# A change to a kernel

A Trainium2 kernel in raw Bass. Each change is traced through the code before it is run; then its result is given, and at the end why.

## The inputs

The reference program's inputs, by name, type and shape:

~~~text
x: float32 [1, 128, 256, 256]
L0_conv_ln_w: float32 [128, 256, 256]
L0_conv_ln_b: float32 [128, 256, 256]
L0_conv_wq: float32 [256, 128]
L0_conv_wk: float32 [256, 128]
L0_conv_wv: float32 [256, 128]
L0_conv_wb: float32 [4, 128]
L0_conv_wg_w: float32 [256, 128]
L0_conv_wg_b: float32 [256]
L0_conv_wrep_w: float32 [128, 256]
L0_conv_wrep_b: float32 [128]
L1_conv_pair_repr: float32 [1, 256, 256, 128]
L1_conv_gate_proj: float32 [256, 256]
L1_conv_qkv_proj: float32 [256, 768]
L1_conv_out_proj: float32 [256, 256]
L1_conv_bias_proj: float32 [128, 8]
~~~

## The kernel

This version passes the check below. Parts that the changes do not touch are left out, as marked.

~~~python
import concourse.bass as bass
from concourse import mybir
from contextlib import ExitStack
F32 = mybir.dt.float32
F32R = mybir.dt.float32r
ALU = mybir.AluOpType
ACT = mybir.ActivationFunctionType
AX = mybir.AxisListType
P = 128
C0 = 128
W = 256
KC = W // P
GROUP = 8
NG = W // GROUP
NH0, D0 = 4, 64
NH1, D1 = 8, 32
EPS = 1e-5
HC = 2
def wait(engine, sem, value):
    if not (isinstance(value, int) and value <= 0):
        engine.wait_ge(sem, value)
# ... lines 22 to 25 left out
def loop_ends_peeled(engine, count, body):
    body(0, True, False)
    with engine.Fori(1, count - 1) as t:
        body(t, False, False)
    body(count - 1, False, True)
class Chain:
    def __init__(self, engine, sem):
        self.engine, self.sem, self.count = engine, sem, 0
# ... lines 34 to 37 left out
def matmul_split(nc, out, left, right, start=True, stop=True):
    (lh, ll), (rh, rl) = left, right
    nc.tensor.matmul(out, lh, rh, start=start, stop=False)
    nc.tensor.matmul(out, lh, rl, start=False, stop=False)
    return nc.tensor.matmul(out, ll, rh, start=False, stop=stop)
def prepare_weights(nc, m, a):
    with ExitStack() as ctx:
        sem = lambda name: ctx.enter_context(nc.semaphore(name))
        sb = lambda name, shape: ctx.enter_context(nc.sbuf_tensor(name, shape, F32))
# ... lines 47 to 54 left out
        w_gate1, w_qkv1, w_out1 = sb("gate1_raw", [P, HC, 256]), sb("qkv1_raw", [P, HC, 768]), sb("out1_raw", [P, HC, 256])
# ... lines 56 to 63 left out
        def _(sp):
# ... lines 65 to 76 left out
            sp.dma_start(wb[0:NH0, :], a["wb"]).then_inc(wb_loaded, 16)
# ... lines 78 to 81 left out
        def _(pool):
            nc.gpsimd.memset(m.ident[:], 0.0).then_inc(ident_step, 1)
# ... lines 84 to 87 left out
        def _(dve):
# ... lines 89 to 93 left out
            chain = Chain(dve, step)
            def split(parts, whole):
                chain(nc.vector.tensor_copy(parts[0][:], whole))
                chain(nc.vector.tensor_tensor(parts[1][:], whole, parts[0][:].bitcast(F32), ALU.subtract))
            nc.vector.tensor_scalar(m.wg_b_half[:], wgb[:], 0.5, None, ALU.mult)
            for c in range(HC):
                for j in range(HC):
# ... lines 101 to 111 stand in the diff
            nc.vector.tensor_copy(wv_t[:], m.psum[1][:, 0:256])
            nc.vector.tensor_copy(wg_t[:], m.psum[1][:, 256:512])
            nc.vector.tensor_scalar(m.wrep_t[:], m.psum[2][:, 0:256].rearrange("p (a o) -> p a o", a=HC), 0.5, None, ALU.mult)
            chain(nc.vector.tensor_copy(m.wb_t[:], m.psum[2][:, 256:288]))
# ... lines 116 to 119 left out
        def _(pe):
# ... lines 121 to 132 left out
            nc.tensor.transpose(m.psum[2][:, 256:288], wb[:], m.ident[0:32, 0:32]).then_inc(turned, 1)
def group_statistics(nc, m, tag, source, with_layer_norm):
    ROWS, TILES = 32, W // 32
    with ExitStack() as ctx:
        sem = lambda name: ctx.enter_context(nc.semaphore(f"{tag}_{name}"))
        sb = lambda name, shape: ctx.enter_context(nc.sbuf_tensor(f"{tag}_{name}", shape, F32))
# ... lines 139 to 153 left out
        def _(sp):
            def body(t):
                for i in range(2):
                    wait(sp, tile_read, 2 * t + i - 1)
                    sp.dma_start(tiles[i], source[:, bass.ds(ROWS * (2 * t + i), ROWS), :]).then_inc(tile_loaded[i], 16)
            loop_first_peeled(sp, TILES // 2, body)
        @block.vector
        def _(dve):
# ... lines 162 to 171 left out
            chain = Chain(dve, step)
# ... lines 173 to 213 left out
ROWS_B = 16
# ... lines 215 to 222 left out
        last = nc.tensor.matmul(banks[g % 2][32 * c:32 * c + 32, :], weights, rows[:, 2 * g:2 * g + 2, :].rearrange("p r c -> p (r c)"),
                                start=True, stop=True, tile_position=(0, 32 * c))
    return last
def project_image_bias(nc, m, x, ln_w, ln_b, scratch):
    with ExitStack() as ctx:
        sem = lambda name: ctx.enter_context(nc.semaphore(f"ib_{name}"))
        size = ROWS_B * W
        view = lambda i: m.stage[:, i * size:(i + 1) * size].rearrange("p (r c) -> p r c", c=W)
        xt, wt, bt = [view(0), view(1)], [view(2), view(3)], [view(4), view(5)]
# ... lines 232 to 238 left out
        def _(sp):
            def load(tile, i):
                rows = bass.ds(ROWS_B * tile, ROWS_B)
# ... lines 242 to 250 left out
            def body(t, first, last):
                for i in range(2):
                    store(2 * t + i, i)
                    if not last:
                        load(2 * t + i + 2, i)
# ... lines 256 to 262 left out
        def _(dve):
            def body(t):
# ... lines 265 to 274 left out
        def _(pool):
            def body(t):
                for i in range(2):
                    pool.wait_ge(scaled, 2 * t + i + 1)
                    nc.gpsimd.tensor_tensor(xt[i], xt[i], wt[i], ALU.mult).then_inc(weighted, 1)
            loop_first_peeled(pool, TILES_B // 2, body)
        @block.tensor
        def _(pe):
            def body(t):
                for i in range(2):
                    tile = 2 * t + i
                    pe.wait_ge(ready, tile + 1)
                    wait(pe, evacuated, tile - 1)
                    project_heads(nc, m, m.psum[2 * i:2 * i + 2], m.wb_t[:], xt[i]).then_inc(projected, 1)
            loop_first_peeled(pe, TILES_B // 2, body)
        @block.scalar
        def _(act):
            def body(t):
# ... lines 293 to 300 left out
def project_pair_bias(nc, m, pair, scratch):
    with ExitStack() as ctx:
        sem = lambda name: ctx.enter_context(nc.semaphore(f"pb_{name}"))
# ... lines 304 to 309 left out
        bank = lambda j: m.psum[4 + j % 4]
# ... lines 311 to 313 left out
        def _(sp):
# ... lines 315 to 322 left out
            def body(t, first, last):
                for i in range(2):
                    store(2 * t + i, i)
                    if not last:
                        load(2 * t + i + 2, i)
# ... lines 328 to 334 left out
        def _(pe):
# ... lines 336 to 340 left out
            def body(t, first, last):
# ... lines 342 to 354 left out
        def copies(engine, copy, own, parity):
            def body(t):
                for i in range(2):
                    tile = 2 * t + i
                    wait(engine, projected, tile - 1)
# ... lines 360 to 366 left out
        def evacuate(tile, i, uses):
# ... lines 368 to 370 left out
            wait(nc.scalar, stored[i], 64 * uses)
            view = evac[i][:].rearrange("p (b n) -> p b n", b=2)
            nc.scalar.activation(view[:, 0, :], m.psum[2 * i][:], ACT.Copy)
            nc.scalar.activation(view[:, 1, :], m.psum[2 * i + 1][:], ACT.Copy).then_inc(evacuated, 1)
        @block.scalar
        def _(act):
            body = copies(act, lambda out, in_: nc.scalar.activation(out, in_, ACT.Copy), copied_act, 0)
            loop_first_peeled(act, TILES_B // 2, body)
            evacuate(TILES_B - 1, 1, TILES_B // 2 - 1)
        @block.vector
        def _(dve):
# ... lines 382 to 387 stand in the diff
        sb = lambda name, shape: ctx.enter_context(nc.sbuf_tensor(f"l0_{name}", shape, F32))
        xt = sb("x", [P, BUFS, TILE, W])
        wt = sb("ln_w", [P, BUFS, TILE, W])
        bt = sb("ln_b", [P, BUFS, TILE, W])
        sb_pair = lambda name, shape: [ctx.enter_context(nc.sbuf_tensor(f"l0_{name}_{part}", shape, F32R)) for part in ("high", "low")]
        xf = sb("xf", [P, 2, W])
        xn = sb_pair("xn", [P, 4, W])
        qk = sb_pair("qk", [P, 2, NH0, W])
        probs = sb("probs", [P, NH0, KC, W])
# ... lines 397 to 401 left out
        neg_max = sb("neg_max", [P, NH0, KC])
# ... lines 403 to 405 left out
        b_s, b_t, b_av, b_out = m.psum[2:4], m.psum[4:6], m.psum[6], m.psum[7]
        loaded = [sem(f"loaded{i}") for i in range(BUFS)]
        y_stored = [sem(f"y_stored{i}") for i in range(2)]
        (xn_step, xn_ready, qa_mm, qb_mm, v_mm, g_mm, qa_high, qb_high, qa_ready, qb_ready, v_ready, g_ready, s_mm, s_ready, exp_ready, inv_ready,
         p_ready, t_mm, t_act, t_dve, av_mm, o_ready, out_mm, y_ready) = (sem(n) for n in (
            "xn_step", "xn_ready", "qa_mm", "qb_mm", "v_mm", "g_mm", "qa_high", "qb_high", "qa_ready", "qb_ready", "v_ready", "g_ready", "s_mm", "s_ready",
            "exp_ready", "inv_ready", "p_ready", "t_mm", "t_act", "t_dve", "av_mm", "o_ready", "out_mm", "y_ready"))
        block = ctx.enter_context(nc.Block())
# ... lines 414 to 420 stand in the diff
            def load(tile, i):
                at = bass.ds(TILE * tile, TILE)
                sp.dma_start(xt[:, i], x[:, at, :]).then_inc(loaded[i], 16)
                sp.dma_start(wt[:, i], ln_w[:, at, :]).then_inc(loaded[i], 16)
# ... lines 425 to 427 left out
            def body(t, first, last):
                for i in range(BUFS):
                    tile = BUFS * t + i
                    sp.wait_ge(y_ready, TILE * (tile + 1))
                    sp.dma_start(x1[:, bass.ds(TILE * tile, TILE), :], y[:, i % 2]).then_inc(y_stored[i % 2], 16)
                    if not last:
                        load(tile + BUFS, i)
# ... lines 435 to 438 left out
        def _(pool):
            def divide(n, h):
                pool.wait_ge(inv_ready, n + 1)
                pool.nop(nofuse=True)
                for c in range(KC):
                    last = nc.gpsimd.tensor_scalar(probs[:, h, c], probs[:, h, c], inv[:, h, c:c + 1], 1.0, ALU.mult, ALU.mult)
                last.then_inc(p_ready, 1)
            def normalise_ahead(t, k, part):
# ... lines 447 to 449 left out
                if part == 0:
                    if j == 0:
                        pool.wait_ge(loaded[i], 48 * (tt + 1))
                    nc.gpsimd.tensor_tensor(whole, xt[:, i, j], m.mean[:], ALU.subtract).then_inc(xn_step, 1)
                    return
                pool.wait_ge(xn_step, 5 * r + part)
                if part == 1:
                    nc.gpsimd.tensor_tensor(whole, whole, m.rstd[:], ALU.mult).then_inc(xn_step, 1)
                elif part == 2:
                    nc.gpsimd.tensor_tensor(whole, whole, wt[:, i, j], ALU.mult).then_inc(xn_step, 1)
                elif part == 3:
                    nc.gpsimd.tensor_tensor(whole, whole, bt[:, i, j], ALU.add).then_inc(xn_step, 1)
                elif part == 4:
                    wait(pool, s_mm, NH0 * (r - 3))
                    pool.nop(nofuse=True)
# ... lines 465 to 485 stand in the diff
                bank, done, free = ((b_qa, qa_mm, v_ready), (b_qb, qb_mm, g_ready))[half]
                pe.wait_ge(xn_ready, r + 1)
                wait(pe, free, r)
                for j in range(2):
                    last = matmul_split(nc, bank[:, j * W:(j + 1) * W], [w[:, 2 * half + j, :] for w in m.wqk], [x_[:, k % 4] for x_ in xn])
                last.then_inc(done, 1)
            def values(r, k):
                pe.wait_ge(qa_ready, r + 1)
                for c in range(KC):
                    last = matmul_split(nc, b_qa[:, c * W:(c + 1) * W], [x_[:, k % 4, c * P:(c + 1) * P] for x_ in xn], [w[:] for w in m.wv_t])
                last.then_inc(v_mm, 1)
            def gates(r, k):
                pe.wait_ge(qb_ready, r + 1)
                for c in range(HC):
                    last = matmul_split(nc, b_qb[:, c * W:(c + 1) * W], [w[:, c * P:(c + 1) * P] for w in m.wg_t], [x_[:, k % 4] for x_ in xn])
                last.then_inc(g_mm, 1)
            def scores(r, k, h):
                n = NH0 * r + h
                pe.wait_ge(qa_ready if h < 2 else qb_ready, r + 1)
                wait(pe, s_ready, n - 1)
                for c in range(KC):
                    last = matmul_split(nc, b_s[h % 2][:, c * W:(c + 1) * W], [q[:, k % 2, h, c * P:(c + 1) * P] for q in qk], [x_[:, k % 4] for x_ in xn])
                last.then_inc(s_mm, 1)
            def transposes(r, h):
                n = NH0 * r + h
                pe.wait_ge(p_ready, n + 1)
                wait(pe, (t_act, t_dve)[h % 2], 2 * r + h // 2)
# ... lines 513 to 515 left out
                last.then_inc(t_mm, 1)
            def attend(r, k, pair):
                pe.wait_ge(t_act, 2 * r + pair + 1)
                pe.wait_ge(t_dve, 2 * r + pair + 1)
                pe.wait_ge(v_ready, r + 1)
                wait(pe, o_ready, r)
# ... lines 522 to 526 left out
                last.then_inc(av_mm, 1)
            def project_out(r, k):
                pe.wait_ge(o_ready, r + 1)
                wait(pe, y_ready, r)
                for c in range(HC):
                    last = nc.tensor.matmul(b_out[:, 0:W], m.wrep_t[:, c, :], o[:, k % 2, c], start=c == 0, stop=c == HC - 1)
                last.then_inc(out_mm, 1)
            queries(0, 0, 0)
# ... lines 535 to 565 stand in the diff
        @block.scalar
        def _(act):
            def exponents(n, h):
                act.wait_ge(s_ready, n + 1)
                for c in range(KC):
                    last = nc.scalar.activation(probs[:, h, c], probs[:, h, c], ACT.Exp, bias=neg_max[:, h, c:c + 1], scale=-1.0,
                                                accum_out=total[:, h, c:c + 1])
                last.then_inc(exp_ready, 1)
            def queries_high(r, k, half):
                bank, done, high = ((b_qa, qa_mm, qa_high), (b_qb, qb_mm, qb_high))[half]
                act.wait_ge(done, r + 1)
                nc.scalar.activation(qk[0][:, k % 2, 2 * half:2 * half + 2], bank[:].rearrange("p (h c) -> p h c", h=2), ACT.Copy).then_inc(high, 1)
            def values_out(r, k):
                act.wait_ge(v_mm, r + 1)
                nc.scalar.activation(v[:, k % 2], b_qa[:].rearrange("p (h c) -> p h c", h=2), ACT.Copy).then_inc(v_ready, 1)
            def gates_out(r, k):
                act.wait_ge(g_mm, r + 1)
                for c in range(HC):
                    last = nc.scalar.activation(gate[:, k % 2, c], b_qb[:, c * W:(c + 1) * W], ACT.Tanh, bias=m.wg_b_half[:, c:c + 1], scale=0.5)
                last.then_inc(g_ready, 1)
            def transposed_out(n, h):
                act.wait_ge(t_mm, n + 1)
                nc.scalar.activation(probs_t[:, h], b_t[0][:].rearrange("p (a c) -> p a c", a=KC), ACT.Copy).then_inc(t_act, 1)
            queries_high(0, 0, 0)
# ... lines 590 to 612 stand in the diff
            def biased(n, h):
                dve.wait_ge(s_mm, n + 1)
                dve.nop(nofuse=True)
                for c in range(KC):
                    last = nc.vector.tensor_tensor_reduce(out=probs[:, h, c], in0=b_s[h % 2][:, c * W:(c + 1) * W], in1=m.bias0[:, c, h], scale=-1.0,
                                                          scalar=3.0e38, op0=ALU.add, op1=ALU.min, accum_out=neg_max[:, h, c:c + 1])
                last.then_inc(s_ready, 1)
            def inverse(n, h):
                dve.wait_ge(exp_ready, n + 1)
                nc.vector.reciprocal(inv[:, h], total[:, h]).then_inc(inv_ready, 1)
            def queries_low(r, k, half):
                bank, high, ready = ((b_qa, qa_high, qa_ready), (b_qb, qb_high, qb_ready))[half]
                at = (slice(None), k % 2, slice(2 * half, 2 * half + 2))
                dve.wait_ge(high, r + 1)
                nc.vector.tensor_tensor(qk[1][at], bank[:].rearrange("p (h c) -> p h c", h=2), qk[0][at].bitcast(F32), ALU.subtract).then_inc(ready, 1)
            def transposed_out(n, h):
                dve.wait_ge(t_mm, n + 1)
                nc.vector.tensor_copy(probs_t[:, h], b_t[1][:].rearrange("p (a c) -> p a c", a=KC)).then_inc(t_dve, 1)
            def gated(r, k):
                dve.wait_ge(av_mm, 2 * r + 2)
                dve.wait_ge(g_ready, r + 1)
                nc.vector.scalar_tensor_tensor(out=o[:, k % 2], in0=gate[:, k % 2], scalar=1.0, in1=b_av[:].rearrange("p (a c) -> p a c", a=HC),
                                               op0=ALU.add, op1=ALU.mult).then_inc(o_ready, 1)
            def residual(t, k):
# ... lines 637 to 639 left out
                dve.wait_ge(out_mm, r + 1)
                if j == 0:
                    wait(dve, y_stored[i % 2], 16 * (BUFS // 2 * tt + i // 2))
                nc.vector.scalar_tensor_tensor(out=y[:, i % 2, j], in0=b_out[:, 0:W], scalar=m.wrep_b[:], in1=xt[:, i, j],
# ... lines 644 to 678 stand in the diff
    UNROLL, LOOK = 4, 3
    BY_DVE = (3,)
    BY_POOL = (1, 4, 6)
    STACK_DMAS = 5
    with ExitStack() as ctx:
        sem = lambda name: ctx.enter_context(nc.semaphore(f"l1_{name}"))
        sb = lambda name, shape, dt=F32: ctx.enter_context(nc.sbuf_tensor(f"l1_{name}", shape, dt))
        xt = sb("x", [P, UNROLL, KC, W])
        xf = sb("xf", [P, HC, W])
        xn = [sb("xn_high", [P, HC, W], F32R), sb("xn_low", [P, HC, W], F32R)]
        qk = [sb("qk_high", [P, 2, HC, W], F32R), sb("qk_low", [P, 2, HC, W], F32R)]
        stack = sb("stack", [3 * D1, 2, 4, 2, HC, W], F32R)
        probs = sb("probs", [P, 4, KC, W])
        probs_t = sb("probs_t", [P, NH1, KC, W])
# ... lines 693 to 715 stand in the diff
        BY_ACT = tuple(h for h in range(NH1) if h not in BY_DVE)
        NOT_POOL = tuple(h for h in range(NH1) if h not in BY_POOL)
        def wait_copied(engine, s, h):
            if h in BY_DVE:
                wait(engine, t_dve, count(s, h, BY_DVE))
            else:
                wait(engine, t_act, count(s, h, BY_ACT))
        def sequences(engine, sequence):
            def body(t, first, last):
                for k in range(UNROLL):
                    sequence(t, k, first and k == 0, UNROLL - 1 - k if last else UNROLL)
            loop_ends_peeled(engine, C0 // UNROLL, body)
        @block.sync
        def _(sp):
            def load(s, i):
                sp.dma_start(xt[:, i], x1[bass.ds(s, 1)].rearrange("o (a p) c -> p (o a) c", p=P)).then_inc(loaded[i], 16)
            def lay_out(s, k):
                wait(sp, s_mm, NH1 * (s - 1))
# ... lines 734 to 738 left out
                def rows(part, what):
                    to = flat(stack[part * D1:(part + 1) * D1, k % 2])
                    return to.rearrange("p a w c t -> p a (w c t)") if what is None else to[:, :, what].rearrange("p a c t -> p a (c t)")
# ... lines 742 to 744 left out
                for part, which, what in ((0, 0, None), (1, 1, 0), (1, 0, 1), (2, 0, 0), (2, 1, 1)):
                    sp.dma_start(rows(part, what), parts(which, what)).then_inc(stacked[k % 2], 16)
# ... lines 747 to 749 left out
            def sequence(t, k, first, left):
# ... lines 751 to 753 left out
                if not first:
                    before, i = s - 1, (k - 1) % UNROLL
                    sp.wait_ge(y_ready, before + 1)
# ... lines 757 to 761 left out
            sp.wait_ge(y_ready, C0)
            sp.dma_start(out[C0 - 1:C0].rearrange("o (a p) c -> p (o a) c", p=P), y[:, (C0 - 1) % 2]).then_inc(y_stored[(C0 - 1) % 2], 16)
            for i in range(2):
                sp.wait_ge(y_stored[i], 16 * C0 // 2)
        @block.tensor
        def _(pe):
# ... lines 768 to 777 stand in the diff
                    for c in range(HC):
                        last = matmul_split(nc, bank[:, j * W:(j + 1) * W], [weights(part, c, j) for part in range(2)], [x_[:, c] for x_ in xn],
                                            start=c == 0, stop=c == HC - 1)
# ... lines 781 to 790 stand in the diff
                for a in range(KC):
                    for c in range(HC):
                        last = matmul_split(nc, b_q[:, a * W:(a + 1) * W], [x_[:, c, a * P:(a + 1) * P] for x_ in xn], [w[:, c] for w in m.w_v1],
                                            start=c == 0, stop=c == HC - 1)
                last.then_inc(v_mm, 1)
            def gates(s):
                pe.wait_ge(k_ready, s + 1)
                by_weights(b_k, lambda part, c, j: m.w_gate1[part][:, c, j * P:(j + 1) * P]).then_inc(g_mm, 1)
            def scores(t, k, h):
# ... lines 800 to 808 stand in the diff
                if h in BY_POOL:
                    pe.wait_ge(p_pool, count(s, h, BY_POOL))
                else:
                    pe.wait_ge(p_dve, count(s, h, NOT_POOL))
# ... lines 813 to 816 left out
                for kc in range(KC):
                    for qc in range(KC):
                        last = nc.tensor.transpose(b_t[h % 2][:, kc * W + qc * P:kc * W + (qc + 1) * P], probs[:, h % 4, qc, kc * P:(kc + 1) * P], m.ident[:])
                last.then_inc(t_mm, 1)
            def attend(s, k, half):
# ... lines 822 to 841 stand in the diff
                last = nc.tensor.transpose(b_k[:, c * P:(c + 1) * P], m.rstd[:, c * P:(c + 1) * P], m.ident[:])
            last.then_inc(stat_mm, 1)
            pe.wait_ge(stat_ready, 1)
            turn(0, 0)
            queries(0)
# ... lines 847 to 853 stand in the diff
                scores(0, 0, h)
            def sequence(t, k, first, left):
                s = UNROLL * t + k
                for h in range(NH1):
# ... lines 858 to 864 left out
                    if h == 1 and not first:
                        attend(s - 1, k + 1, 1)
                    if h == 2 and left:
# ... lines 868 to 879 stand in the diff
            attend(C0 - 1, C0 - 1, 1)
            project_out(C0 - 1, C0)
        @block.scalar
        def _(act):
# ... lines 884 to 890 stand in the diff
                act.wait_ge(x_whole, s + 1)
                nc.scalar.activation(xn[0][:], xf[:], ACT.Copy).then_inc(x_high, 1)
            def high(what, s, t, k):
                bank, done, mine = ((b_q, q_mm, q_high), (b_k, k_mm, k_high))[what]
                act.wait_ge(done, s + 1)
                wait(act, stacked[(k - 1) % 2], 16 * STACK_DMAS * (UNROLL // 2 * t + (k + 1) // 2))
                nc.scalar.activation(qk[0][:, what], bank[:].rearrange("p (a c) -> p a c", a=HC), ACT.Copy).then_inc(mine, 1)
            def values_out(s, k):
                act.wait_ge(v_mm, s + 1)
                nc.scalar.activation(v[:, k % 2], b_q[:].rearrange("p (a c) -> p a c", a=KC), ACT.Copy).then_inc(v_ready, 1)
            def gates_out(s, k):
                act.wait_ge(g_mm, s + 1)
                nc.scalar.activation(gate[:, k % 2], b_k[:].rearrange("p (a c) -> p a c", a=HC), ACT.Tanh, scale=0.5).then_inc(g_ready, 1)
            def transposed_out(n, h):
                act.wait_ge(t_mm, n + 1)
                nc.scalar.activation(probs_t[:, h], b_t[h % 2][:].rearrange("p (a c) -> p a c", a=KC), ACT.Copy).then_inc(t_act, 1)
# ... lines 907 to 915 left out
            def sequence(t, k, first, left):
                s = UNROLL * t + k
                for h in range(NH1):
# ... lines 919 to 923 left out
                    if h == 0 and left:
                        high(1, s + 1, t, k + 1)
                    if h == 2 and left:
# ... lines 927 to 933 stand in the diff
            sequences(act, sequence)
        @block.vector
# ... lines 936 to 942 stand in the diff
                if h in BY_POOL:
                    return
                dve.wait_ge(inv_ready, n + 1)
# ... lines 946 to 948 left out
                last.then_inc(p_dve, 1)
            def transposed_out(n, h):
                dve.wait_ge(t_mm, n + 1)
                nc.vector.tensor_copy(probs_t[:, h], b_t[h % 2][:].rearrange("p (a c) -> p a c", a=KC)).then_inc(t_dve, 1)
# ... lines 953 to 959 stand in the diff
                bank, high, ready = ((b_q, q_high, q_ready), (b_k, k_high, k_ready))[what]
                dve.wait_ge(high, s + 1)
                nc.vector.tensor_tensor(qk[1][:, what], bank[:].rearrange("p (a c) -> p a c", a=HC), qk[0][:, what].bitcast(F32), ALU.subtract).then_inc(ready, 1)
            def gated(s, k):
# ... lines 964 to 976 stand in the diff
            dve.wait_ge(stat_ready, 1)
            group_norm(0)
            low(0, 0)
# ... lines 980 to 986 left out
            def sequence(t, k, first, left):
                s = UNROLL * t + k
                for h in range(NH1):
# ... lines 990 to 994 left out
                    elif left:
                        divide(n + LOOK - 1, s + 1, h + LOOK - 1 - NH1)
                    if h in BY_DVE:
# ... lines 998 to 1009 stand in the diff
            gated(C0 - 1, C0 - 1)
            residual(C0 // UNROLL - 1, UNROLL - 1)
        @block.gpsimd
        def _(pool):
# ... lines 1014 to 1026 stand in the diff
                for c in range(KC):
                    last = nc.gpsimd.tensor_scalar(probs[:, h % 4, c], probs[:, h % 4, c], inv[:, h % 4, c:c + 1], 1.0, ALU.mult, ALU.mult)
                last.then_inc(pool_step, 1)
                pool.wait_ge(pool_step, count(s, h, BY_POOL))
                nc.gpsimd.tensor_tensor(probs[:, h % 4], probs[:, h % 4], m.bias1[:, :, h], ALU.add).then_inc(p_pool, 1)
# ... lines 1032 to 1036 left out
            def sequence(t, k, first, left):
                s = UNROLL * t + k
                for h in range(NH1):
                    n, ahead = NH1 * s + h, h + LOOK - 1
                    if ahead < NH1 and ahead in BY_POOL:
# ... lines 1042 to 1053 stand in the diff
    m = Memory()
    with ExitStack() as ctx:
        sb = lambda name, shape: ctx.enter_context(nc.sbuf_tensor(name, shape, F32))
        m.psum = [ctx.enter_context(nc.psum_tensor(f"bank{i}", [P, 512], F32)) for i in range(8)]
        m.ident = sb("ident", [P, P])
        m.averager = sb("averager", [P, P])
        def pair(name, shape):
            return [ctx.enter_context(nc.sbuf_tensor(f"{name}_{part}", shape, F32R)) for part in ("high", "low")]
# ... lines 1062 to 1065 left out
        m.wb_t = sb("wb_t", [C0, 32])
        m.wg_b_half = sb("wg_b_half", [P, HC])
        m.wrep_b = sb("wrep_b", [C0, 1])
        m.w_pair = sb("w_pair", [P, 32])
# ... lines 1070 to 1076 stand in the diff
        m.rstd = sb("rstd", [P, W])
        image_bias = nc.dram_tensor("image_bias", (NH0, W, W), F32).ap()
        pair_bias = nc.dram_tensor("pair_bias", (NH1, W, W), F32).ap()
        x1 = nc.dram_tensor("x1", (C0, W, W), F32).ap()
# ... lines 1081 to 1111 left out
~~~

## The check

Each version is built for the chip and then run in the instruction-level simulator with its race detector on. The run must end, and the outputs must be finite and agree with the reference within bounds. A version can fail by a data race, a semaphore race, a deadlock, NaN or inf, wrong values, a read of memory that it has not written, or a refusal by the build. The simulator fills memory that was never written with NaN and refuses most reads of bytes that still belong to an earlier tile.

## Change 1, to the kernel above

~~~diff
--- before.py
+++ after.py
@@ -101,11 +101,10 @@
                     columns = lambda at: w_qkv1[:, c, at + j * P:at + (j + 1) * P].rearrange("p (a d) -> p d a", d=D1)
                     nc.vector.tensor_scalar(wqk1[:, c, 0, j].rearrange("p (d a) -> p d a", d=D1), columns(0), D1 ** -0.5, None, ALU.mult)
                     nc.vector.tensor_copy(wqk1[:, c, 1, j].rearrange("p (d a) -> p d a", d=D1), columns(256))
-            chain(nc.vector.tensor_scalar(w_out1[:], w_out1[:], 0.5, None, ALU.mult))
+            chain(nc.vector.tensor_scalar(m.w_out1[:], w_out1[:], 0.5, None, ALU.mult))
             split(m.w_qk1, wqk1[:])
             split(m.w_v1, w_qkv1[:, :, 512:768])
             split(m.w_gate1, w_gate1[:])
-            split(m.w_out1, w_out1[:])
             dve.wait_ge(folded, 1)
             chain(nc.vector.tensor_scalar(wqk[:], m.psum[0][:].rearrange("p (h c) -> p h c", h=NH0), D0 ** -0.5, None, ALU.mult))
             dve.wait_ge(turned, 1)
@@ -382,6 +381,7 @@
             loop_first_peeled(dve, TILES_B // 2, copies(dve, nc.vector.tensor_copy, copied_dve, 1))
 def layer0(nc, m, x, ln_w, ln_b, x1):
     UNROLL, TILE = 8, 2
+    LOOK = 3
     BUFS = UNROLL // TILE
     with ExitStack() as ctx:
         sem = lambda name: ctx.enter_context(nc.semaphore(f"l0_{name}"))
@@ -414,7 +414,7 @@
         def rows(engine, row):
             def body(t, first, last):
                 for k in range(UNROLL):
-                    row(UNROLL * t + k, k, first and k == 0, last and k == UNROLL - 1)
+                    row(t, k, first and k == 0, UNROLL - 1 - k if last else UNROLL)
             loop_ends_peeled(engine, W // UNROLL, body)
         @block.sync
         def _(sp):
@@ -465,21 +465,20 @@
                     nc.gpsimd.tensor_scalar(high, whole, 1.0, 1.0, ALU.mult, ALU.mult).then_inc(xn_step, 1)
                 else:
                     nc.gpsimd.tensor_tensor(low, whole, high.bitcast(F32), ALU.subtract).then_inc(xn_ready, 1)
-            for r in range(2):
+            for r in range(3):
                 for part in range(6):
                     normalise_ahead(0, r, part)
-            divide(0, 0)
-            divide(1, 1)
-            def body(t, first, last):
-                for k in range(UNROLL):
-                    for h in range(NH0):
-                        n = NH0 * (UNROLL * t + k) + h
-                        if not (last and k == UNROLL - 1 and h >= 2):
-                            divide(n + 2, (h + 2) % NH0)
-                        if not (last and k >= UNROLL - 2):
-                            for part in ((0, 1), (2,), (3, 4), (5,))[h]:
-                                normalise_ahead(t, k + 2, part)
-            loop_ends_peeled(pool, W // UNROLL, body)
+            for h in range(LOOK - 1):
+                divide(h, h)
+            def row(t, k, first, left):
+                for h in range(NH0):
+                    n = NH0 * (UNROLL * t + k) + h
+                    if h + LOOK - 1 < NH0 or left:
+                        divide(n + LOOK - 1, (h + LOOK - 1) % NH0)
+                    if left >= 3:
+                        for part in ((0, 1), (2,), (3, 4), (5,))[h]:
+                            normalise_ahead(t, k + 3, part)
+            rows(pool, row)
         @block.tensor
         def _(pe):
             def queries(r, k, half):
@@ -535,31 +534,31 @@
             queries(0, 0, 1)
             values(0, 0)
             gates(0, 0)
-            scores(0, 0, 0)
-            scores(0, 0, 1)
-            def row(r, k, first, last):
-                scores(r, k, 2)
-                transposes(r, 0)
-                if not first:
-                    attend(r - 1, k + 1, 1)
-                if not last:
-                    queries(r + 1, k + 1, 0)
-                scores(r, k, 3)
-                transposes(r, 1)
-                if not last:
-                    queries(r + 1, k + 1, 1)
-                if not first:
-                    project_out(r - 1, k + 1)
-                if not last:
-                    scores(r + 1, k + 1, 0)
-                transposes(r, 2)
-                attend(r, k, 0)
-                if not last:
-                    values(r + 1, k + 1)
-                    scores(r + 1, k + 1, 1)
-                transposes(r, 3)
-                if not last:
-                    gates(r + 1, k + 1)
+            queries(1, 1, 0)
+            for h in range(LOOK):
+                scores(0, 0, h)
+            def row(t, k, first, left):
+                r = UNROLL * t + k
+                for h in range(NH0):
+                    if h + LOOK < NH0:
+                        scores(r, k, h + LOOK)
+                    elif left:
+                        scores(r + 1, k + 1, h + LOOK - NH0)
+                    transposes(r, h)
+                    if h == 0 and left:
+                        queries(r + 1, k + 1, 1)
+                    if h == 0 and not first:
+                        attend(r - 1, k + 1, 1)
+                    if h == 1 and left:
+                        values(r + 1, k + 1)
+                    if h == 1 and not first:
+                        project_out(r - 1, k + 1)
+                    if h == 2:
+                        if left:
+                            gates(r + 1, k + 1)
+                        attend(r, k, 0)
+                    if h == 3 and left >= 2:
+                        queries(r + 2, k + 2, 0)
             rows(pe, row)
             attend(W - 1, W - 1, 1)
             project_out(W - 1, W - 1)
@@ -590,23 +589,25 @@
             queries_high(0, 0, 1)
             values_out(0, 0)
             gates_out(0, 0)
-            exponents(0, 0)
-            exponents(1, 1)
-            def row(r, k, first, last):
-                n = NH0 * r
-                transposed_out(n, 0)
-                exponents(n + 2, 2)
-                if not last:
-                    queries_high(r + 1, k + 1, 0)
-                exponents(n + 3, 3)
-                if not last:
-                    queries_high(r + 1, k + 1, 1)
-                transposed_out(n + 2, 2)
-                if not last:
-                    exponents(n + 4, 0)
-                    values_out(r + 1, k + 1)
-                    exponents(n + 5, 1)
-                    gates_out(r + 1, k + 1)
+            queries_high(1, 1, 0)
+            for h in range(LOOK):
+                exponents(h, h)
+            def row(t, k, first, left):
+                r = UNROLL * t + k
+                for h in range(NH0):
+                    n = NH0 * r + h
+                    if h % 2 == 0:
+                        transposed_out(n, h)
+                    if h + LOOK < NH0 or left:
+                        exponents(n + LOOK, (h + LOOK) % NH0)
+                    if h == 0 and left:
+                        queries_high(r + 1, k + 1, 1)
+                    if h == 1 and left:
+                        values_out(r + 1, k + 1)
+                    if h == 2 and left:
+                        gates_out(r + 1, k + 1)
+                    if h == 3 and left >= 2:
+                        queries_high(r + 2, k + 2, 0)
             rows(act, row)
         @block.vector
         def _(dve):
@@ -644,35 +645,30 @@
                                                op0=ALU.add, op1=ALU.add).then_inc(y_ready, 1)
             queries_low(0, 0, 0)
             queries_low(0, 0, 1)
-            biased(0, 0)
-            biased(1, 1)
-            inverse(0, 0)
-            inverse(1, 1)
-            def body(t, first_body, last_body):
-                for k in range(UNROLL):
-                    r, first, last = UNROLL * t + k, first_body and k == 0, last_body and k == UNROLL - 1
-                    n = NH0 * r
-                    biased(n + 2, 2)
-                    if not first:
+            queries_low(1, 1, 0)
+            for h in range(LOOK):
+                biased(h, h)
+            for h in range(LOOK - 1):
+                inverse(h, h)
+            def row(t, k, first, left):
+                r = UNROLL * t + k
+                for h in range(NH0):
+                    n = NH0 * r + h
+                    if h + LOOK < NH0 or left:
+                        biased(n + LOOK, (h + LOOK) % NH0)
+                    if h == 1 and not first:
                         gated(r - 1, k + 1)
-                    inverse(n + 2, 2)
-                    if not last:
-                        queries_low(r + 1, k + 1, 0)
-                    biased(n + 3, 3)
-                    transposed_out(n + 1, 1)
-                    if not last:
+                    if h % 2:
+                        transposed_out(n, h)
+                    if h + LOOK - 1 < NH0 or left:
+                        inverse(n + LOOK - 1, (h + LOOK - 1) % NH0)
+                    if h == 0 and left:
                         queries_low(r + 1, k + 1, 1)
-                    if not first:
+                    if h == 2 and not first:
                         residual(t, k - 1)
-                    inverse(n + 3, 3)
-                    if not last:
-                        biased(n + 4, 0)
-                        inverse(n + 4, 0)
-                        biased(n + 5, 1)
-                    transposed_out(n + 3, 3)
-                    if not last:
-                        inverse(n + 5, 1)
-            loop_ends_peeled(dve, W // UNROLL, body)
+                    if h == 3 and left >= 2:
+                        queries_low(r + 2, k + 2, 0)
+            rows(dve, row)
             gated(W - 1, W - 1)
             residual(W // UNROLL - 1, UNROLL - 1)
 def layer1(nc, m, x1, out):
@@ -693,23 +689,25 @@
         v = sb("v", [P, 2, KC, HC * P])
         gate = sb("gate", [P, 2, HC, W])
         o = sb("o", [P, HC, W])
-        on = [sb("o_high", [P, HC, W], F32R), sb("o_low", [P, HC, W], F32R)]
         y = sb("y", [P, 2, KC, W])
         neg_max = sb("neg_max", [P, 4, KC])
         total = sb("total", [P, 4, KC])
         inv = sb("inv", [P, 4, KC])
         by_channel = sb("by_channel", [P, 2, HC])
-        b_q, b_k = m.psum[0], m.psum[1]
-        b_s, b_t, b_av, b_out = m.psum[2:4], m.psum[4:6], m.psum[6], m.psum[7]
+        b_q = m.psum[0]
+        b_k = m.psum[1]
+        b_s, b_t, b_av = m.psum[2:5], m.psum[5:7], m.psum[7]
+        S_BANK = (0, 1, 2, 0, 1, 2, 0, 1)
+        S_BACK = (2, 2, 3, 3, 3, 3, 3, 3)
         loaded = [sem(f"loaded{i}") for i in range(UNROLL)]
         y_stored = [sem(f"y_stored{i}") for i in range(2)]
         stacked = [sem(f"stacked{i}") for i in range(2)]
         (stat_mm, stat_ready, x_mm, x_whole, x_high, x_ready, q_mm, k_mm, v_mm, g_mm, q_high, k_high, q_ready, k_ready, v_ready, g_ready,
-         s_mm, max_ready, exp_ready, inv_ready, pool_step, p_dve, p_pool, t_mm, t_act, t_dve, av_mm, o_whole, o_high, o_ready, out_mm,
+         s_mm, max_ready, exp_ready, inv_ready, pool_step, p_dve, p_pool, t_mm, t_act, t_dve, av_mm, o_ready, out_mm,
          y_ready) = (sem(n) for n in (
             "stat_mm", "stat_ready", "x_mm", "x_whole", "x_high", "x_ready", "q_mm", "k_mm", "v_mm", "g_mm", "q_high", "k_high", "q_ready",
             "k_ready", "v_ready", "g_ready", "s_mm", "max_ready", "exp_ready", "inv_ready", "pool_step", "p_dve", "p_pool", "t_mm", "t_act",
-            "t_dve", "av_mm", "o_whole", "o_high", "o_ready", "out_mm", "y_ready"))
+            "t_dve", "av_mm", "o_ready", "out_mm", "y_ready"))
         block = ctx.enter_context(nc.Block())
         def count(s, h, heads):
             return len(heads) * s + len([g for g in heads if g <= h])
@@ -768,10 +766,10 @@
             def turn(t, k):
                 s, i, tt = UNROLL * t + k, k % UNROLL, t + k // UNROLL
                 pe.wait_ge(loaded[i], 16 * (tt + 1))
-                wait(pe, y_ready, s - 2)
+                wait(pe, v_ready, s - 1)
                 for c in range(HC):
                     for a in range(KC):
-                        last = nc.tensor.transpose(b_out[:, c * W + a * P:c * W + (a + 1) * P], xt[:, i, a, c * P:(c + 1) * P], m.ident[:])
+                        last = nc.tensor.transpose(b_q[:, c * W + a * P:c * W + (a + 1) * P], xt[:, i, a, c * P:(c + 1) * P], m.ident[:])
                 last.then_inc(x_mm, 1)
             def by_weights(bank, weights):
                 for j in range(HC):
@@ -781,10 +779,9 @@
                 return last
             def queries(s):
                 pe.wait_ge(x_ready, s + 1)
-                wait(pe, v_ready, s)
                 by_weights(b_q, lambda part, c, j: m.w_qk1[part][:, c, 0, j]).then_inc(q_mm, 1)
             def keys(s):
-                wait(pe, g_ready, s)
+                wait(pe, y_ready, s - 2)
                 by_weights(b_k, lambda part, c, j: m.w_qk1[part][:, c, 1, j]).then_inc(k_mm, 1)
             def values(s):
                 pe.wait_ge(q_ready, s + 1)
@@ -800,9 +797,9 @@
                 n = NH1 * (UNROLL * t + k) + h
                 if h == 0:
                     pe.wait_ge(stacked[k % 2], 16 * STACK_DMAS * (UNROLL // 2 * t + k // 2 + 1))
-                wait(pe, exp_ready, n - 1)
+                wait(pe, exp_ready, n + 1 - S_BACK[h])
                 for c in range(KC):
-                    last = nc.tensor.matmul(b_s[h % 2][:, c * W:(c + 1) * W], stack[:, k % 2, h % 4, 0, h // 4, c * P:(c + 1) * P],
+                    last = nc.tensor.matmul(b_s[S_BANK[h]][:, c * W:(c + 1) * W], stack[:, k % 2, h % 4, 0, h // 4, c * P:(c + 1) * P],
                                             stack[:, k % 2, h % 4, 1, h // 4], start=True, stop=True)
                 last.then_inc(s_mm, 1)
             def transposes(s, h):
@@ -822,20 +819,19 @@
                 for h in range(4 * half, 4 * half + 4):
                     wait_copied(pe, s, h)
                 pe.wait_ge(v_ready, s + 1)
-                wait(pe, o_whole, s)
+                wait(pe, o_ready, s)
                 for kc in range(KC):
                     for j in range(4):
                         h = 4 * half + j
                         last = nc.tensor.matmul(b_av[D1 * j:D1 * (j + 1), half * W:(half + 1) * W], v[:, k % 2, kc, h * D1:(h + 1) * D1],
                                                 probs_t[:, h, kc], start=kc == 0, stop=kc == KC - 1, tile_position=(0, D1 * j))
                 last.then_inc(av_mm, 1)
-            def project_out(s, x_turned):
+            def project_out(s, gates_before):
                 pe.wait_ge(o_ready, s + 1)
-                pe.wait_ge(x_whole, x_turned)
+                pe.wait_ge(g_ready, gates_before)
                 for a in range(KC):
                     for c in range(HC):
-                        last = matmul_split(nc, b_out[:, a * W:(a + 1) * W], [x_[:, c, a * P:(a + 1) * P] for x_ in on], [w[:, c] for w in m.w_out1],
-                                            start=c == 0, stop=c == HC - 1)
+                        last = nc.tensor.matmul(b_k[:, a * W:(a + 1) * W], o[:, c, a * P:(a + 1) * P], m.w_out1[:, c], start=c == 0, stop=c == HC - 1)
                 last.then_inc(out_mm, 1)
             for c in range(HC):
                 nc.tensor.transpose(b_q[:, c * P:(c + 1) * P], m.mean[:, c * P:(c + 1) * P], m.ident[:])
@@ -847,7 +843,6 @@
             keys(0)
             values(0)
             gates(0)
-            pe.wait_ge(x_whole, 1)
             turn(0, 1)
             queries(1)
             for h in range(LOOK):
@@ -868,12 +863,12 @@
                         values(s + 1)
                     if h == 3 and left:
                         gates(s + 1)
-                    if h == 4 and not first:
-                        project_out(s - 1, s + 2 if left else C0)
+                    if h == 4 and left >= 2:
+                        turn(t, k + 2)
                     if h == 5:
                         attend(s, k, 0)
-                    if h == 6 and left >= 2:
-                        turn(t, k + 2)
+                    if h == 6 and not first:
+                        project_out(s - 1, s + 2 if left else C0)
                     if h == 7 and left >= 2:
                         queries(s + 2)
             sequences(pe, sequence)
@@ -884,7 +879,7 @@
             def exponents(n, h):
                 act.wait_ge(max_ready, n + 1)
                 for c in range(KC):
-                    last = nc.scalar.activation(probs[:, h % 4, c], b_s[h % 2][:, c * W:(c + 1) * W], ACT.Exp, bias=neg_max[:, h % 4, c:c + 1],
+                    last = nc.scalar.activation(probs[:, h % 4, c], b_s[S_BANK[h]][:, c * W:(c + 1) * W], ACT.Exp, bias=neg_max[:, h % 4, c:c + 1],
                                                 accum_out=total[:, h % 4, c:c + 1])
                 last.then_inc(exp_ready, 1)
             def x_parts(s):
@@ -927,7 +922,7 @@
                         values_out(s + 1, k + 1)
                     if h == 3 and left:
                         gates_out(s + 1, k + 1)
-                    if h == 6 and left >= 2:
+                    if h == 5 and left >= 2:
                         x_parts(s + 2)
                     if h == 7 and left >= 2:
                         high(0, s + 2, t, k + 2)
@@ -936,7 +931,7 @@
         def _(dve):
             def maxima(n, h):
                 dve.wait_ge(s_mm, n + 1)
-                nc.vector.tensor_reduce(neg_max[:, h % 4], b_s[h % 2][:].rearrange("p (a c) -> p a c", a=KC), AX.X, ALU.max, negate=True).then_inc(max_ready, 1)
+                nc.vector.tensor_reduce(neg_max[:, h % 4], b_s[S_BANK[h]][:].rearrange("p (a c) -> p a c", a=KC), AX.X, ALU.max, negate=True).then_inc(max_ready, 1)
             def divide(n, s, h):
                 dve.wait_ge(exp_ready, n + 1)
                 nc.vector.reciprocal(inv[:, h % 4], total[:, h % 4]).then_inc(inv_ready, 1)
@@ -953,7 +948,7 @@
             def group_norm(s):
                 dve.wait_ge(x_mm, s + 1)
                 for c in range(HC):
-                    last = nc.vector.tensor_scalar(xf[:, c], b_out[:, c * W:(c + 1) * W], by_channel[:, 0, c:c + 1], by_channel[:, 1, c:c + 1],
+                    last = nc.vector.tensor_scalar(xf[:, c], b_q[:, c * W:(c + 1) * W], by_channel[:, 0, c:c + 1], by_channel[:, 1, c:c + 1],
                                                    ALU.subtract, ALU.mult)
                 last.then_inc(x_whole, 1)
             def low(what, s):
@@ -964,13 +959,13 @@
                 dve.wait_ge(av_mm, 2 * s + 2)
                 dve.wait_ge(g_ready, s + 1)
                 nc.vector.scalar_tensor_tensor(out=o[:], in0=gate[:, k % 2], scalar=1.0, in1=b_av[:].rearrange("p (a c) -> p a c", a=HC),
-                                               op0=ALU.add, op1=ALU.mult).then_inc(o_whole, 1)
+                                               op0=ALU.add, op1=ALU.mult).then_inc(o_ready, 1)
             def residual(t, k):
                 s, i = UNROLL * t + k, k % UNROLL
                 tt = t + (k - i) // UNROLL
                 dve.wait_ge(out_mm, s + 1)
                 wait(dve, y_stored[i % 2], 16 * (UNROLL // 2 * tt + i // 2))
-                nc.vector.tensor_tensor(y[:, i % 2], b_out[:].rearrange("p (a c) -> p a c", a=KC), xt[:, i], ALU.add).then_inc(y_ready, 1)
+                nc.vector.tensor_tensor(y[:, i % 2], b_k[:].rearrange("p (a c) -> p a c", a=KC), xt[:, i], ALU.add).then_inc(y_ready, 1)
             dve.wait_ge(stat_mm, 1)
             nc.vector.tensor_copy(by_channel[:, 0], b_q[:, 0:HC * P].rearrange("p (c n) -> p c n", n=P)[:, :, 0])
             nc.vector.tensor_copy(by_channel[:, 1], b_k[:, 0:HC * P].rearrange("p (c n) -> p c n", n=P)[:, :, 0]).then_inc(stat_ready, 1)
@@ -998,12 +993,12 @@
                         transposed_out(n, h)
                     if h == 0 and left:
                         low(1, s + 1)
-                    if h == 1 and not first:
+                    if h == 2 and not first:
                         gated(s - 1, k + 1)
-                    if h == 4 and not first:
+                    if h == 4 and left >= 2:
+                        group_norm(s + 2)
+                    if h == 6 and not first:
                         residual(t, k - 1)
-                    if h == 6 and left >= 2:
-                        group_norm(s + 2)
                     if h == 7 and left >= 2:
                         low(0, s + 2)
             sequences(dve, sequence)
@@ -1014,13 +1009,6 @@
             def x_low(s):
                 pool.wait_ge(x_high, s + 1)
                 nc.gpsimd.tensor_tensor(xn[1][:], xf[:], xn[0][:].bitcast(F32), ALU.subtract).then_inc(x_ready, 1)
-            def o_parts(s):
-                pool.wait_ge(o_whole, s + 1)
-                wait(pool, out_mm, s)
-                pool.nop(nofuse=True)
-                nc.gpsimd.tensor_scalar(on[0][:], o[:], 1.0, 1.0, ALU.mult, ALU.mult).then_inc(o_high, 1)
-                pool.wait_ge(o_high, s + 1)
-                nc.gpsimd.tensor_tensor(on[1][:], o[:], on[0][:].bitcast(F32), ALU.subtract).then_inc(o_ready, 1)
             def divide(n, s, h):
                 pool.wait_ge(inv_ready, n + 1)
                 pool.nop(nofuse=True)
@@ -1042,12 +1030,9 @@
                         divide(n + LOOK - 1, s, ahead)
                     elif ahead >= NH1 and left and ahead - NH1 in BY_POOL:
                         divide(n + LOOK - 1, s + 1, ahead - NH1)
-                    if h == 1 and not first:
-                        o_parts(s - 1)
-                    if h == 6 and left >= 2:
+                    if h == 5 and left >= 2:
                         x_low(s + 2)
             sequences(pool, sequence)
-            o_parts(C0 - 1)
 class Memory:
     pass
 def build(nc, x, ln_w, ln_b, wq, wk, wv, wb, wg_w, wg_b, wrep_w, wrep_b, pair_repr, gate_proj, qkv_proj, out_proj, bias_proj, out):
@@ -1070,7 +1055,7 @@
         m.w_qk1 = pair("w_qk1", [P, HC, 2, HC, P])
         m.w_v1 = pair("w_v1", [P, HC, 256])
         m.w_gate1 = pair("w_gate1", [P, HC, 256])
-        m.w_out1 = pair("w_out1", [P, HC, 256])
+        m.w_out1 = sb("w_out1", [P, HC, 256])
         m.bias0 = sb("bias0", [P, KC, NH0, W])
         m.bias1 = sb("bias1", [P, KC, NH1, W])
         m.mean = sb("mean", [P, W])
~~~

### Trace

1. Hunks in order.
- `prepare_weights`: `m.w_out1` is written directly and its split goes.
- `layer0`: `LOOK = 3` is added and `rows` passes `t` and `left`.
- Layer 0 pool: normalisation runs three rows ahead and `divide` two heads ahead.
- Layer 0 PE, ACT and DVE: new head loops over banks `b_qa`, `b_qb`, `b_s`, `b_t`, `b_av`, `b_out`.
- `layer1` storage: `on` goes. `b_q` is bank 0, `b_k` bank 1, `b_s` banks 2-4, `b_t` 5-6, `b_av` 7. `S_BANK` and `S_BACK` appear, and `o_whole` and `o_high` go.
- Layer 1 PE: `turn` writes `b_q`, `queries` loses its wait, `keys` waits on `y_ready`, and `project_out` writes `b_k` with plain matmuls. The preamble loses its `x_whole` wait.
- Layer 1 ACT, DVE and pool: `S_BANK` is used, calls move, and `o_parts` goes.
- `Memory`: `w_out1` becomes one F32 tensor.

2. Is `m.w_out1` written before it is read, and is it legal? `chain(nc.vector.tensor_scalar(m.w_out1[:], w_out1[:], 0.5, ...))` writes all [P, HC, 256]. The matmul takes `o[:, c, a * P:(a + 1) * P]` and `m.w_out1[:, c]`, both F32, with 256 output columns inside a 2 KiB bank. Each half `a` opens with `start=c == 0` and finishes before the next half, so cleared bits hurt no open sum. Memory use shrinks. The operands are legal.

3. Layer 0, `probs` with four slots. `biased(n+3)` writes the slot of head n-1. It waits `s_mm >= n+4`. PE issues `scores(n+3)` after `transposes(n-1)`, and the Trainium skill (TensorE page) says matmuls complete in program order. The old reader is therefore finished. At n=0, head 3 uses a fresh slot. `neg_max`, `total` and `inv` are covered by the same chain, since `transposes(n-1)` waited `p_ready`.

4. Layer 0, `b_s` has two banks with lookahead 3. `wait(pe, s_ready, n - 1)` makes head 2 wait for one `biased`, which DVE issues in its preamble. Before it DVE does `queries_low(1, 1, 0)`, fed by ACT `queries_high(1, 1, 0)` and PE `queries(1, 1, 0)`. That needs `xn_ready` 2 and `v_ready` 1, and ACT `values_out(0, 0)` comes earlier. There is no cycle.

5. Layer 0, `xn` slots. Normalising row r waits `s_mm >= 4*(r-3)`, so all scores of row r-4 are done, and its values and gates were issued before `scores(r-4, 3)`. In loop row r-3 that demands only rows up to r-4, so it can be met. `left >= 3` ends the work at row 255.

6. Layer 0, `qk`, `v`, `gate`. `queries(r+2, ., 0)` at h=3 follows all scores of row r. `values(r+1)` at h=1 follows `attend(r-1, ., 1)` at h=0. `gates(r+1)` at h=2 follows `project_out(r-1)` at h=1, whose `o_ready >= r` proves that `gated(r-1)` has read the gate slot. `b_qa` is reused for queries only after `v_ready`, and `b_qb` only after `g_ready`. DVE at h=1 waits `av_mm >= 2r`, which PE gives at h=0. In the last row `left` is 0 and no call reaches row 256.

7. Layer 1, score banks. h=7 uses bank index 1, last used by h=4, and waits `exp_ready >= n-2`, exactly head 4. The next h=0 shares an index with h=6 and waits n-1, exact. h=1 after h=7 is also two back and exact. h=2 last met h=5, five back, and waits more strictly. The counts agree.

8. Layer 1, `b_k`. `keys(s+1)` overwrites what `project_out(s-2)` left there. `wait(pe, y_ready, s - 2)` with argument s+1 gives s-1, which `residual(s-2)` supplies. `project_out(s-1)` waits `g_ready` s+2, or C0 at the end, which `gates_out(s+1)` supplies. Both are exact.

9. Layer 1, `b_q`. Who last used it before `turn`? In the preamble PE issues `turn(0, 0)`, `queries(0)`, `keys(0)`, `values(0)`, `gates(0)`, `turn(0, 1)`. `values(0)` fills `b_q` and ACT reads it in `nc.scalar.activation(v[:, k % 2], b_q[:]...)`, which raises `v_ready` to 1. `turn(0, 1)` has s=1 and does `wait(pe, v_ready, s - 1)`, a value of 0, which the helper skips. Its other wait is `loaded[1] >= 16`, a DMA. The transposes then write `b_q`.

10. Does an earlier PE wait close this? `gates(0)` waits `k_ready >= 1`, raised by DVE `low(1, 0)` after ACT `high(1, 0)`. Neither waits for `values_out(0)`. The ACT preamble is left out, so its order there is unseen. The steady loop settles the matter with printed ACT lines.

11. Middle trip, sequence s=10. PE issues `values(11)` at h=2, and `turn` for sequence 12 at h=4. The old content belongs to sequence 11, whose evacuation sets `v_ready` to 12. The wait is 12-1 = 11, which `values_out(10)` already met one sequence earlier. One evacuation is missing.

12. Other orderings for s=10 between h=2 and h=4. `gates(11)` waits `k_ready` 12, derived from `high(1, 11)` at ACT h=0, before `values_out(11)` at ACT h=2. `scores` for head 7 waits for exponents through head 4, which on ACT with lookahead 3 belongs to h=1. `transposes` of head 4 waits `p_pool` for head 4, again rooted in that exponent. Its bank wait is in left-out lines; a bank guard needs head 2's copy. Where that copy stands against `values_out(11)` is also left out, though `transposed_out` seems to lead each h. DVE `gated(9)` does not depend on it. No printed wait orders `values_out(11)` before the `turn` transposes.

13. Was the dropped wait the guard? `queries` formerly had `wait(pe, v_ready, s)`, the exact count for the same bank. Now `turn` comes first and carries a count one lower, unlike `keys` in step 8. The Trainium skill (PSUM page) says a TensorE write beside a ScalarE read of one bank and quadrant is a collision, and that nothing arbitrates it.

14. Remaining layer 1 places. `o`: `gated(s-1)` follows `attend(s-1, 1)`, itself after `project_out(s-2)`, so it is safe. `xn`: `x_parts(s+2)` follows the turn, after `gates(s+1)`. `gate`: `gates_out(s+1)` at ACT h=3 against DVE `gated(s-1)` at h=2 leans on the maxima of head 6, partly in unseen lines. No cycle appears: `turn` waits for less than before, and `group_norm(s+2)` and `x_parts(s+2)` follow it at h=4 and h=5.

15. Weighing. Layer 0 and the weights hold. The first fault expected is the unordered PE write of `b_q` in `turn` against ACT's read in `values_out`, possible from `turn(0, 1)` and repeated in every sequence. Wrong values would be only a consequence. The forecast is a data race.

Verdict before the run: it fails with a data race (chance of passing: 7 in 100).

### Result

The version failed with a data race.

~~~text
PsumBankConflict: PSUM bank conflict (core 0): Activation READ(bank0) and the earlier PE WRITE(bank0) both use PSUM bank 0, partitions 0-31, and nothing orders them: the earlier instruction is PE instruction #19787 and engine Activation is only synchronized with PE instructions through #19771.
Prior Instruction I-7819 :  PE Matmult out=[dt.float32@bank0_set+384:[[512, 128], [1, 128]]] in=[dt.float32@ident_set:[[128, 128], [1, 128]], dt.float32@l1_x_set+896:[[2048, 128], [1, 128]]] start_tensor_calc=True stop_tensor_calc=True is_transpose=True tile_size=(128, 128) tile_position=(0, 0)  update:S[l1_x_mm]++1
Current Instruction I-9989 : ACT Activation wait:S[l1_v_mm]>=1 out=[dt.float32@l1_v_set:[[1024, 128], [1, 512]]] in=[dt.float32@bank0_set:[[512, 128], [1, 512]], 0, 1, 0] func=ActivationFunctionType.Copy  update:S[l1_v_ready]++1
~~~

## Trying a fix

Step 9 found this. The Activation read waiting `l1_v_mm>=1` is `values_out(0)`; PE #19787, updating `l1_x_mm`, is the last transpose of `turn(0, 1)`. Step 11 recounts the same slip for later sequences. `turn(s)` needs `values_out(s-1)`, hence `v_ready` at least s.

~~~diff
--- before.py
+++ after.py
@@ -767,5 +767,5 @@
                 s, i, tt = UNROLL * t + k, k % UNROLL, t + k // UNROLL
                 pe.wait_ge(loaded[i], 16 * (tt + 1))
-                wait(pe, v_ready, s - 1)
+                wait(pe, v_ready, s)
                 for c in range(HC):
                     for a in range(KC):
~~~

Each turn now waits for the evacuation of the preceding values, in the preamble and in the loop. The turn at h=4 needs `values_out(s + 1)` from ACT h=2, fed by `values(s + 1)` at PE h=2, so no printed cycle appears. The risk is the left-out ACT preamble: it must likely run `values_out(0)` before `x_parts(1)`. The first `keys` calls rest on similar order through `x_ready`. A hidden second race is possible but less likely. Chance of passing: 86 in 100.

The patched version passed the check.

The pass confirms that `wait(pe, v_ready, s)` orders bank 0 and that the left-out ACT preamble causes no deadlock; the patched version was not run on a chip. The patch cures the fault, adding no more order than it needs. It gives up `turn` running beside the preceding `values_out`. "Each turn now waits" is false: `turn(0, 0)` has s=0, and the helper skips that wait. The forecast guessed at the preamble.

## Why change 1 failed

The deciding rule, that one PSUM bank needs an order between PE writes and ACT reads, is in the message and in the Trainium skill (PSUM page). Before the change `turn` wrote `b_out`, and `queries`, the next writer of `b_q`, held `wait(pe, v_ready, s)`. That page has the hardware raise `PSUM_COLLISION` without arbitrating, and colliding readers get wrong data, so the result on a chip can be wrong too.

The trace in hindsight. Step 9 decided it, and step 10 rightly ruled out `gates(0)`.

Step 8, "`keys(s+1)` overwrites what `project_out(s-2)` left there", is false for s=0 and s=1. No `project_out` has run then, the `y_ready` wait is -1 or 0 and is skipped, and the old content is that of `gates(s)`. The patched version passed with no further wait in `keys`, so the order comes from elsewhere. It likely comes through `x_ready`: `queries(2)` waits for it, and ACT issues `x_parts(2)` at h=5, after `gates_out(1)` at h=3. For `keys(1)` the same order would rest on the left-out ACT preamble.

Step 15, "repeated in every sequence", is false: `left >= 2` leaves out the last two, and a later overlap was not reported.

Steps 10, 12 and 14 lean partly on left-out lines. The first result settles step 10's doubt about the ACT preamble: nothing there protects the pair.

To carry over. When a producer is moved onto a PSUM bank that others use, recount its free-bank wait for the first trip against that bank's previous reader, and see whether the helper drops the wait at 0. A guard removed from the next writer must reappear in full on the new first writer, unless other waits already give that order.
